# A change to a kernel

A Trainium2 kernel in raw Bass. Each change is traced through the code before it is run; then its result is given, and at the end why.

## The inputs

From the reference program:

~~~python
kernel_name = 'mk_decoder_postln_d1_seqx_r8_d112e0'
~~~

The reference program's inputs, by name, type and shape:

~~~text
x: float32 [4, 256, 128]
ctx_1024: float32 [4, 256, 128]
mask_BxSxS2_if1: int32 [4, 256, 256]
L0_attn_Wq: float32 [128, 128]
L0_attn_Wk: float32 [128, 128]
L0_attn_Wv: float32 [128, 128]
L0_attn_Wo: float32 [128, 128]
L0_attn_b_o: float32 [128]
L0_attn_rel_k_emb: float32 [65, 8]
L0_attn_rel_v_emb: float32 [65, 8]
L0_xattn_Wq: float32 [128, 128]
L0_xattn_bq: float32 [128]
L0_xattn_Wk: float32 [128, 128]
L0_xattn_bk: float32 [128]
L0_xattn_Wv: float32 [128, 128]
L0_xattn_bv: float32 [128]
L0_xattn_Wo: float32 [128, 128]
L0_xattn_bo: float32 [128]
L0_ffn_w1_w: float32 [512, 128]
L0_ffn_w1_s: float32 [512]
L0_ffn_w2_w: float32 [512, 128]
L0_ffn_w2_s: float32 [512]
L0_ffn_h1_w: float32 [512, 512]
L0_ffn_h1_s: float32 [512]
L0_ffn_h2_w: float32 [512, 512]
L0_ffn_h2_s: float32 [512]
L0_ffn_w3_w: float32 [128, 512]
L0_ffn_w3_s: float32 [128]
~~~

## The kernel

This version passes the check below. Parts that the changes do not touch are left out, as marked.

~~~python
from contextlib import ExitStack
import concourse.bass as bass
from concourse import mybir
F32 = mybir.dt.float32
BF16 = mybir.dt.bfloat16
I32 = mybir.dt.int32
ALU = mybir.AluOpType
ACT = mybir.ActivationFunctionType
AX = mybir.AxisListType
P = 128
B, S, D = 4, 256, 128
H, DK = 16, 8
G, K4 = 4, 4
PAIRS = H // 2
STACK = [(0, 0), (0, 1), (0, 2), (1, 0), (1, 1), (2, 0)]
SHIFT = len(STACK) * DK
WIDE = 128
TOK = B * S
NT = TOK // P
HID = 512
NO = HID // P
MAX_REL = 32
NREL = 2 * MAX_REL + 1
BLK = 64
WIN = [0, 32, 96, 128]
VWIN = WIN + [(w + P) % S for w in WIN]
EPS = 1e-5
NEG = -1.0e9
HALO = 384
BH = B * H
VC = DK + 1
HI, MID, LO = range(P, P + 3)
LAST, FIRST = P + 3, P + 4
WQ, WK, WV, WO = range(4)
ROW_BO, ROW_XBV, ROW_XBO, ROW_S3 = range(4)
COL_XBQ, COL_XBK, COL_S1, COL_S2, COL_H1, COL_H2 = 0, 1, 2, 2 + NO, 2 + 2 * NO, 2 + 3 * NO
def build(nc, x, xT, ctxT, mask, consts, ones, w_self, relk, relv, relv_far, w_cross, vectors, columns,
          w1, w2, h1, h2, w3, out):
    with ExitStack() as ctx:
        def sb(name, shape, dt=F32, stack=ctx):
            return stack.enter_context(nc.sbuf_tensor(name, shape, dt))
        def sem(name):
            return ctx.enter_context(nc.semaphore(name))
        ps = ctx.enter_context(nc.psum_tensor("ps", [P, 8, 512], F32))
        con = sb("con", [P, P + 8])
        ident = con[:, 0:P]
        w_sb = sb("w_sb", [P, 4, D])
        xw_sb = sb("xw_sb", [P, 4, D])
        rows = sb("rows", [P, 4, D])
        cols = sb("cols", [P, 2 + 4 * NO])
        kT = sb("kT", [P, TOK])
        v_nat = sb("v_nat", [P, NT, D])
        near = sb("near", [P, S, BH])
        rv = sb("rv", [P, P * DK + WIDE - 2 * DK])
        pvs = sb("pvs", [P, 2, BH, VC])
        half_pow = sb("half_pow", [P, NT])
        mv = sb("mv", [P, 3, NT, 2])
        rstd = sb("rstd", [P, 3, NT])
        stats = sb("stats", [P, NT, 6])
        early = ExitStack()
        table = sb("table", [P, 2 * P], BF16, stack=early)
        rvfar = sb("rvfar", [P, 4, DK], stack=early)
        q_st = sb("q_st", [P, PAIRS, 2, B, S], BF16, stack=early)
        k_st = sb("k_st", [P, 2, PAIRS, 2, 2 * S], BF16, stack=early)
        V_RUN = 2 * B * 2 * H * 2 * VC
# ... lines 66 to 73 left out
        mt = sb("mt", [3 * H, B, S], BF16, stack=early)
        with ExitStack() as projecting:
            relraw = sb("relraw", [P, 2 * P], stack=projecting)
            cut_bf = sb("cut_bf", [P, 2, 2 * P], BF16, stack=projecting)
            q_part = sb("q_part", [P, 2, 3, 512], BF16, stack=projecting)
            k_part = sb("k_part", [P, 2, 2, 3, 512], BF16, stack=projecting)
        far = sb("far", [P, 2, 512], stack=early)
        early.close()
        x_nat = sb("x_nat", [P, NT, D])
        mask_sb = sb("mask_sb", [P, NT, S], I32)
        w1_sb = sb("w1_sb", [P, HID])
        w2_sb = sb("w2_sb", [P, HID])
        h1_sb = sb("h1_sb", [P, NO, HID])
        h2_sb = sb("h2_sb", [P, NO, HID])
        w3_sb = sb("w3_sb", [P, NO, D])
        rvo = sb("rvo", [BH, S, DK])
        lsum = sb("lsum", [P, 2, BH])
        num = sb("num", [P, 2, BH, DK])
        catt = sb("catt", [P, 2, BH, DK])
        cattT = sb("cattT", [P, TOK])
        y = sb("y", [P, NT, D])
        xb = sb("xb", [P, 2, NT, D])
        xn = sb("xn", [P, 3, NT, D])
        xnT = sb("xnT", [P, 2, TOK])
        qT = sb("qT", [P, TOK])
        keep = sb("keep", [P, NT, S])
        pen = sb("pen", [P, NT, S])
        sc = sb("sc", [P, NT, S])
        smax = sb("smax", [P, NT])
        ssum = sb("ssum", [P, NT])
        srec = sb("srec", [P, NT])
        silu = sb("silu", [P, 2, 512])
        flat = near[:, :, :].rearrange("p i m -> p (i m)")
        left = flat[:, 0:2 * 512].rearrange("p (n t) -> p n t", n=2)
        at = 2 * 512
        cut = flat[:, at:at + 5 * 2 * P].rearrange("p (n u) -> p n u", n=5)
        at += 5 * 2 * P
        xT_sb = flat[:, at:at + B * HALO].rearrange("p (b j) -> p b j", b=B)
        ctx_sb = flat[:, at + B * HALO:at + B * HALO + TOK]
        hid = flat[:, 0:2 * NO * TOK].rearrange("p (l f o t) -> p l f o t", l=2, f=2, o=NO)
        at = 2 * NO * TOK
        pT = flat[:, at:at + 2 * TOK].rearrange("p (t j i) -> p t j i", t=NT, j=2)
        cT = flat[:, at + 2 * TOK:at + 3 * TOK]
        q_way = nc.dram_tensor("q_way", [2, len(STACK), D, 512], BF16, kind="Internal").ap()
        k_way = nc.dram_tensor("k_way", [2, 2, 3, D, 512], BF16, kind="Internal").ap()
        m_way = nc.dram_tensor("m_way", [B, 3, 2, PAIRS, S], BF16, kind="Internal").ap()
        ld_x = [sem(f"ld_x{n}") for n in range(2)]
        ld_table, ld_cross, ld_relv = sem("ld_table"), sem("ld_cross"), sem("ld_relv")
        ld_tail, ld_weights = sem("ld_tail"), sem("ld_weights")
        mask_used, xb_done, w3_scaled = sem("mask_used"), sem("xb_done"), sem("w3_scaled")
        proj_ready, upper_done, parts_done = sem("proj_ready"), sem("upper_done"), sem("parts_done")
# ... lines 125 to 148 left out
        xn_done, xnT_ready, xnT_copied = sem("xn_done"), sem("xnT_ready"), sem("xnT_copied")
        qT_ready, qT_copied = sem("qT_ready"), sem("qT_copied")
        xs_ready, xs_max, xs_exp = sem("xs_ready"), sem("xs_max"), sem("xs_exp")
        pT_ready, pT_copied = sem("pT_ready"), sem("pT_copied")
        cT_ready, cT_copied = sem("cT_ready"), sem("cT_copied")
        gate_ready, silu_done, gate_done = sem("gate_ready"), sem("silu_done"), sem("gate_done")
        mid1_ready, mid1_done = sem("mid1_ready"), sem("mid1_done")
        mid2_ready, mid2_done = sem("mid2_ready"), sem("mid2_done")
        ffn_ready, stored = sem("ffn_ready"), sem("stored")
        N_TABLE, N_CROSS, N_RELV, N_TAIL, N_WEIGHTS = 2, 4, 2, 4, 5
        N_Q_WAYS, N_Q_STACK = 3, 2
        N_K_WAYS, N_K_STACK = 1, 6
        CUTS = [("q", 0, 0), ("k", 1, 0), ("q", 0, 1), ("k", 1, 1), ("k", 0, 0), ("k", 0, 1)]
        Q_CUT = [CUTS.index(("q", 0, half)) for half in range(2)]
        K_CUT = [[CUTS.index(("k", side, half)) for half in range(2)] for side in range(2)]
        def heads_of(near, b, half, g):
            return near[:, half * P:(half + 1) * P, :].rearrange("p i (h b) -> p b h i", b=B)[
                :, b, K4 * g:K4 * g + K4, :]
        def units():
            for q in range(B * 2 * G):
                yield q, q // 8, q // G % 2, q % G
        Q_ZERO = 6
        REL_AFTER = [0] + [2] * 6 + [4] + [3] * 5 + [1, 0, 0]
        assert sum(REL_AFTER) == S // 8
        BANKS = ((4, 5, 0, 1), (6, 7, 2, 3))
        block = ctx.enter_context(nc.Block())
        @block.sync
        def _(sp):
            sp.dma_start(w_sb[:], w_self).then_inc(ld_x[0], 16)
            for n in range(2):
                sp.dma_start(xT_sb[:, 2 * n:2 * n + 2, :], xT[:, 2 * n:2 * n + 2, :]).then_inc(ld_x[n], 16)
            for dst, src in ((con, consts), (relraw, relk)):
                sp.dma_start(dst[:], src).then_inc(ld_table, 16)
            for dst, src in ((ctx_sb, ctxT), (xw_sb[:], w_cross), (cols[:], columns),
                             (rows[:], vectors.partition_broadcast(P))):
                sp.dma_start(dst, src).then_inc(ld_cross, 16)
            for side in range(2):
                r = side * BLK + SHIFT
                sp.dma_start(k_st[r:(side + 1) * BLK].rearrange("p f a b j -> p (f a b j)"),
                             ones.partition_broadcast(BLK - SHIFT)).then_inc(ones_placed, 16)
            sp.dma_start(rvfar[:], relv_far).then_inc(ld_relv, 16)
            slide = bass.AP(relv.tensor, 0, [[DK, P], [1, P * DK + WIDE - 2 * DK]])
            sp.dma_start(rv[:], slide).then_inc(ld_relv, 16)
            def write_parts(c):
                what, side, half = CUTS[c]
                sp.wait_ge(parts_done, c + 1)
                if what == "k":
                    sp.dma_start(k_way[side, half].rearrange("m c t -> c m t"),
                                 k_part[:, side, half]).then_inc(parts_out[c], 16)
                    return
                for part in range(3):
                    p0, n = [p for p, _ in STACK].index(part), 3 - part
                    sp.dma_start(q_way[half, p0:p0 + n].rearrange("p c t -> c p t"),
                                 q_part[:, half, part:part + 1, :].to_broadcast([P, n, 512])
                                 ).then_inc(parts_out[c], 16)
            def stack_parts(c):
                what, side, half = CUTS[c]
                sp.wait_ge(parts_out[c], 16 * (N_K_WAYS if what == "k" else N_Q_WAYS))
                if c == 0:
                    sp.wait_ge(zeros_set, 1)
                    sp.wait_ge(zeros_set_pool, 1)
                for e in range(2):
                    if what == "q":
# ... lines 212 to 233 left out
            for b in range(B):
                sp.wait_ge(negm_copied, b + 1)
                sp.dma_start(m_way[b].rearrange("m e a i -> (m e a) i"), mt[:, b, :]).then_inc(shift_out[b], 16)
                sp.wait_ge(shift_out[b], 16)
                if b == 0:
                    sp.wait_ge(rel_ready, S // 8)
                for e in range(2):
                    r = e * BLK + SHIFT
                    sp.dma_start(q_st[r:r + 3, :, e, b, :], m_way[b, :, e]).then_inc(shift_placed[b], 16)
            sp.wait_ge(pv_done, 4 * 8)
            for f in range(2):
                sp.dma_start(x_nat[:, 4 * f:4 * f + 4, :],
                             x.rearrange("(b f p) d -> f p b d", f=2, p=P)[f]).then_inc(ld_tail, 16)
                sp.dma_start(mask_sb[:, 4 * f:4 * f + 4, :],
                             mask.rearrange("(b f p) j -> f p b j", f=2, p=P)[f]).then_inc(ld_tail, 16)
            for dst, src in ((w1_sb[:], w1), (w2_sb[:], w2),
                             (h1_sb[:], h1.rearrange("(k p) o -> p k o", p=P)),
                             (h2_sb[:], h2.rearrange("(k p) o -> p k o", p=P)),
                             (w3_sb[:], w3.rearrange("(k p) o -> p k o", p=P))):
                sp.dma_start(dst, src).then_inc(ld_weights, 16)
            for f in range(2):
                sp.wait_ge(xn_done, 2 * NT + 4 * f + 4)
                sp.dma_start(out.rearrange("(b f p) d -> f p b d", f=2, p=P)[f],
                             xn[:, 2, 4 * f:4 * f + 4, :]).then_inc(stored, 16)
            sp.wait_ge(stored, 16 * 2)
        @block.tensor
        def _(pe):
            mm, turn = nc.tensor.matmul, nc.tensor.transpose
            for n in range(4):
                if n % 2 == 0:
                    pe.wait_ge(ld_x[n // 2], 16 * (2 - n // 2))
                mm(ps[:, n, :], w_sb[:, (WQ, WK)[n % 2], :], xT_sb[:, n // 2 * 2:n // 2 * 2 + 2, 0:S],
                   start=True, stop=True).then_inc(proj_ready, 1)
            pe.wait_ge(ld_cross, 16 * N_CROSS)
            for n in range(2):
                mm(ps[:, 6 + n, :], xw_sb[:, WK, :], ctx_sb[:, n * 512:(n + 1) * 512],
                   start=True, stop=True).then_inc(kT_ready, 1)
            for n in range(2 * B):
                b, side = n // 2, n % 2
# ... lines 273 to 321 left out
            def turn_maxima(b):
                pe.wait_ge(negm_done, b + 1)
                for half in range(2):
                    last = turn(ps[0:3 * H, 2, half * P:(half + 1) * P], negm_st[:, half, b, :], ident)
                last.then_inc(negm_turned, 1)
# ... lines 327 to 348 left out
            def vw_run(b, side, half, h):
                at = (((b * 2 + side) * 2 + half) * H + h) * 2 * VC
                return vw[:, at:at + WIDE]
# ... lines 352 to 391 left out
            values(*before)
            def relative_values(job):
                if job >= 4:
                    pe.wait_ge(relv_even, job - 3)
                    pe.wait_ge(relv_odd, job - 3)
                for e in range(16):
                    n = 16 * job + e
                    o = 2 * n - WIN[2 * n // BLK]
                    r0 = (P - 2 - o) * DK
                    last = mm(ps[:, job % 4, e * 2 * DK:e * 2 * DK + WIDE],
                              near[:, 2 * n:2 * n + 2, :].rearrange("p i m -> p (i m)"),
                              rv[:, r0:r0 + WIDE], start=True, stop=True)
                last.then_inc(relv_ready, 1)
            def turn_relative_values(f):
                pe.wait_ge(relv_even, 4 * f + 4)
                pe.wait_ge(relv_odd, 4 * f + 4)
                for d in range(DK):
                    last = turn(ps[:, BANKS[f][0], d * BH:(d + 1) * BH], rvo[:, f * P:(f + 1) * P, d],
                                con[0:BH, 0:BH])
                last.then_inc(relv_turned, 1)
            def turn_heads(f):
                pe.wait_ge(catt_done, f + 1)
                for b in range(B):
                    last = turn(ps[:, BANKS[f][1], b * P:(b + 1) * P],
                                catt[:, f, b * H:(b + 1) * H, :].rearrange("p h d -> p (h d)"), ident)
                last.then_inc(cattT_ready, 1)
            def attention_out(f):
                pe.wait_ge(cattT_copied, f + 1)
                for b in range(B):
                    t = 4 * f + b
                    last = mm(ps[:, BANKS[f][0], b * D:(b + 1) * D], cattT[:, t * P:(t + 1) * P], w_sb[:, WO, :],
                              start=True, stop=True)
                last.then_inc(att_ready, 1)
            def turn_x(layer, f):
                for b in range(B):
                    t = 4 * f + b
                    pe.wait_ge(xn_done, NT * layer + t + 1)
                    last = turn(ps[:, BANKS[f][1 + layer], b * P:(b + 1) * P], xn[:, layer, t, :], ident)
                last.then_inc(xnT_ready, 1)
            def cross_q(f):
                pe.wait_ge(xnT_copied, f + 1)
                mm(ps[:, BANKS[f][0], :], xw_sb[:, WQ, :], xnT[:, 0, f * 512:(f + 1) * 512],
                   start=True, stop=True).then_inc(qT_ready, 1)
            def cross_scores(f):
                pe.wait_ge(relv_even, 4 * f + 4 + 2 * (1 - f))
                pe.wait_ge(relv_odd, 4 * f + 4 + 2 * (1 - f))
                pe.wait_ge(qT_copied, f + 1)
                for b in range(B):
                    t = 4 * f + b
                    last = mm(ps[:, BANKS[f][2 + b // 2], b % 2 * S:(b % 2 + 1) * S], qT[:, t * P:(t + 1) * P],
                              kT[:, b * S:(b + 1) * S], start=True, stop=True)
                    if b % 2:
                        last.then_inc(xs_ready, 1)
            def turn_probabilities(f):
                for b in range(B):
                    t = 4 * f + b
                    pe.wait_ge(xs_exp, t + 1)
                    for jh in range(2):
                        last = turn(ps[:, BANKS[f][b // 2], (b % 2 * 2 + jh) * P:(b % 2 * 2 + jh + 1) * P],
                                    sc[:, t, jh * P:(jh + 1) * P], ident)
                    if b % 2:
                        last.then_inc(pT_ready, 1)
            def cross_values(f):
                pe.wait_ge(xv_biased, 2)
                for b in range(B):
                    pe.wait_ge(pT_copied, 2 * f + b // 2 + 1)
                    for jh in range(2):
                        last = mm(ps[:, BANKS[f][2], b * P:(b + 1) * P], v_nat[:, 2 * b + jh, :],
                                  pT[:, 4 * f + b, jh, :], start=(jh == 0), stop=(jh == 1))
                last.then_inc(cT_ready, 1)
            def cross_out(f):
                pe.wait_ge(cT_copied, f + 1)
                for b in range(B):
                    t = 4 * f + b
                    last = mm(ps[:, BANKS[f][3], b * D:(b + 1) * D], cT[:, t * P:(t + 1) * P], xw_sb[:, WO, :],
                              start=True, stop=True)
                last.then_inc(xatt_ready, 1)
            def gate(f, o):
                if f == 0 and o == 0:
                    pe.wait_ge(ld_weights, 16 * N_WEIGHTS)
                if o == 0:
                    pe.wait_ge(xnT_copied, 3 + f)
                if o >= 2:
                    pe.wait_ge(gate_done, 4 * f + o - 1)
                for e, w in ((0, w1_sb), (1, w2_sb)):
                    last = mm(ps[:, BANKS[f][o % 2 * 2 + e], :], w[:, o * P:(o + 1) * P],
                              xnT[:, 1, f * 512:(f + 1) * 512], start=True, stop=True)
                last.then_inc(gate_ready, 1)
            def hidden(layer, f, o):
                w, given, ready = ((h1_sb, gate_done, mid1_ready), (h2_sb, mid1_done, mid2_ready))[layer]
                pe.wait_ge(given, NO * (f + 1))
                for k in range(NO):
                    last = mm(ps[:, BANKS[f][o], :], w[:, k, o * P:(o + 1) * P],
                              hid[:, layer, f, k, :], start=(k == 0), stop=(k == NO - 1))
                last.then_inc(ready, 1)
            def network_out(f):
                if f == 0:
                    pe.wait_ge(w3_scaled, 1)
                pe.wait_ge(mid2_done, NO * (f + 1))
                for b in range(B):
                    for k in range(NO):
                        last = mm(ps[:, BANKS[f][0], b * D:(b + 1) * D], hid[:, 0, f, k, b * P:(b + 1) * P],
                                  w3_sb[:, k, :], start=(k == 0), stop=(k == NO - 1))
                last.then_inc(ffn_ready, 1)
            for job in range(5):
                relative_values(job)
            turn_relative_values(0)
            relative_values(5)
# ... lines 500 to 539 left out
        def _(act):
            run = nc.scalar.activation
            act.wait_ge(ld_table, 16 * N_TABLE)
            for half in range(2):
                act.wait_ge(proj_ready, 2 * half + 1)
                run(q_part[:, half, 0, :], ps[:, 2 * half, :], ACT.Copy).then_inc(upper_done, 1)
                act.wait_ge(proj_ready, 2 * half + 2)
                for side, bias in ((1, con[:, FIRST:FIRST + 1]), (0, con[:, LAST:LAST + 1])):
                    run(k_part[:, side, half, 0, :], ps[:, 2 * half + 1, :], ACT.Identity,
                        bias=bias).then_inc(upper_done, 1)
            act.wait_ge(ld_cross, 16 * N_CROSS)
            for n in range(2):
                act.wait_ge(kT_ready, n + 1)
                run(kT[:, n * 512:(n + 1) * 512], ps[:, 6 + n, :], ACT.Identity,
                    bias=cols[:, COL_XBK:COL_XBK + 1]).then_inc(kT_copied, 1)
            act.wait_ge(ones_set, 1)
            for n in range(2 * B):
                b, side = n // 2, n % 2
                act.wait_ge(v_ready, n + 1)
                for half in range(2):
                    last = run(vw_at[:, b, side, half, :, :, 0:DK].rearrange("p h e d -> p e h d"),
# ... lines 561 to 563 left out
            for n in range(2):
                act.wait_ge(xv_ready, n + 1)
                run(v_nat[:, 4 * n:4 * n + 4, :].rearrange("p t d -> p (t d)"), ps[:, 4 + n, :],
                    ACT.Copy).then_inc(xv_copied, 1)
            def copy_maxima(b):
                act.wait_ge(negm_turned, b + 1)
                run(mt[:, b, :], ps[0:3 * H, 2, 0:S], ACT.Copy).then_inc(negm_copied, 1)
            for n in range(S // 8):
                if n == sum(REL_AFTER[:2 * G]):
                    copy_maxima(0)
                act.wait_ge(rel_ready, n + 1)
                run(near[:, 8 * n:8 * n + 8, :].rearrange("p i m -> p (i m)"), ps[:, 6 + n % 2, :],
                    ACT.Copy).then_inc(rel_copied, 1)
            for q, b, half, g in units():
                act.wait_ge(far_ready, q + 1)
                if q >= 2:
                    act.wait_ge(pv_done, q - 1)
                run(far[:, q % 2, :], ps[:, 5 + q % 2, :], ACT.Exp, scale=float(DK) ** -0.5).then_inc(exp_far, 1)
                if q % 8 == 0 and b + 1 < B:
                    copy_maxima(b + 1)
                act.wait_ge(near_added, q + 1)
                tile = heads_of(near, b, half, g)
                run(tile, tile, ACT.Exp, scale=float(DK) ** -0.5).then_inc(exp_near, 1)
            def odd_values(job):
                act.wait_ge(relv_ready, job + 1)
                run(rvo[:, 32 * job + 1:32 * (job + 1):2, :],
                    ps[BH:P, job % 4, 0:32 * DK].rearrange("p (i e d) -> p i e d", e=2, d=DK)[:, :, 0, :],
                    ACT.Copy).then_inc(relv_odd, 1)
            def copy_half(to, f, bank, ready, count, done, bias=None):
                act.wait_ge(ready, count)
                o, i = to[:, f * 512:(f + 1) * 512], ps[:, BANKS[f][bank], :]
                if bias is None:
                    run(o, i, ACT.Copy).then_inc(done, 1)
                else:
                    run(o, i, ACT.Identity, bias=bias).then_inc(done, 1)
            def copy_heads(f):
                copy_half(cattT, f, 1, cattT_ready, f + 1, cattT_copied)
            def copy_x(layer, f):
                copy_half(xnT[:, layer, :], f, 1 + layer, xnT_ready, 2 * layer + f + 1, xnT_copied)
            def copy_q(f):
                copy_half(qT, f, 0, qT_ready, f + 1, qT_copied, cols[:, COL_XBQ:COL_XBQ + 1])
            def cross_exp(f):
                for t in range(4 * f, 4 * f + 4):
                    act.wait_ge(xs_max, t // 2 + 1)
                    run(sc[:, t, :], sc[:, t, :], ACT.Exp, bias=smax[:, t:t + 1],
                        accum_out=ssum[:, t:t + 1]).then_inc(xs_exp, 1)
            def copy_probabilities(f):
                for n in range(2):
                    act.wait_ge(pT_ready, 2 * f + n + 1)
                    t = 4 * f + 2 * n
                    run(pT[:, t:t + 2, :, :].rearrange("p t j i -> p (t j i)"), ps[:, BANKS[f][n], :],
                        ACT.Copy).then_inc(pT_copied, 1)
            def copy_context(f):
                copy_half(cT, f, 2, cT_ready, f + 1, cT_copied)
            def silu_gate(f, o):
                n = NO * f + o
                act.wait_ge(gate_ready, n + 1)
                if n >= 2:
                    act.wait_ge(gate_done, n - 1)
                run(silu[:, n % 2, :], ps[:, BANKS[f][o % 2 * 2], :], ACT.Silu,
                    scale=cols[:, COL_S1 + o:COL_S1 + o + 1]).then_inc(silu_done, 1)
            def gelu(layer, f, o):
                ready, done, c = ((mid1_ready, mid1_done, COL_H1), (mid2_ready, mid2_done, COL_H2))[layer]
                act.wait_ge(ready, NO * f + o + 1)
                run(hid[:, 1 - layer, f, o, :], ps[:, BANKS[f][o], :], ACT.Gelu,
                    scale=cols[:, c + o:c + o + 1]).then_inc(done, 1)
            for job in range(5):
                odd_values(job)
            copy_heads(0)
            for job in range(5, 8):
                odd_values(job)
            copy_x(0, 0)
# ... lines 636 to 660 left out
        def _(pool):
            nc.gpsimd.memset(vw[:], 1.0).then_inc(ones_set, 1)
            nc.gpsimd.memset(q_st[:, Q_ZERO:].rearrange("p a e b i -> p (a e b i)").bitcast(F32), 0.0
                             ).then_inc(zeros_set_pool, 1)
            nc.gpsimd.memset(half_pow[:], -0.5).then_inc(pool_step, 1)
            pool.wait_ge(ld_relv, 16 * N_RELV)
            for b in range(B):
# ... lines 668 to 680 left out
            pool.wait_ge(pool_step, 1)
            def reciprocal_deviation(layer, f):
                n = 2 * layer + f
                pool.wait_ge(ln_var, n + 1)
                r = rstd[:, layer, 4 * f:4 * f + 4]
                nc.gpsimd.tensor_scalar(r, mv[:, layer, 4 * f:4 * f + 4, 1], EPS, None, ALU.add
                                        ).then_inc(pool_step, 1)
                pool.wait_ge(pool_step, 2 + n)
                nc.gpsimd.tensor_tensor(r, r, half_pow[:, 4 * f:4 * f + 4], ALU.pow).then_inc(ln_rstd, 1)
            pool.wait_ge(ld_cross, 16 * N_CROSS)
            pool.wait_ge(ld_tail, 16 * N_TAIL)
            nc.gpsimd.tensor_tensor(xb[:, 0], x_nat[:], rows[:, ROW_BO:ROW_BO + 1, :].to_broadcast([P, NT, D]),
                                    ALU.add).then_inc(xb_done, 1)
            for f in range(2):
                t = slice(4 * f, 4 * f + 4)
                nc.gpsimd.tensor_scalar(pen[:, t, :], mask_sb[:, t, :], 0.0, NEG, ALU.is_equal, ALU.mult
                                        ).then_inc(mask_used, 1)
                pool.wait_ge(mask_used, 2 * f + 1)
                nc.gpsimd.tensor_scalar(keep[:, t, :], pen[:, t, :], 0.0, None, ALU.is_equal
                                        ).then_inc(mask_used, 1)
            pool.wait_ge(ld_weights, 16 * N_WEIGHTS)
            nc.gpsimd.tensor_tensor(w3_sb[:], w3_sb[:], rows[:, ROW_S3:ROW_S3 + 1, :].to_broadcast([P, NO, D]),
                                    ALU.mult).then_inc(w3_scaled, 1)
            for f in range(2):
                reciprocal_deviation(0, f)
# ... lines 706 to 714 left out
        def _(dve):
            v = nc.vector
            steps = [0]
            def settle(ins):
                steps[0] += 1
                ins.then_inc(dve_step, 1)
                dve.wait_ge(dve_step, steps[0])
            def col(c):
                return con[:, c:c + 1]
            v.memset(q_st[:, 0:Q_ZERO].rearrange("p a e b i -> p (a e b i)").bitcast(F32), 0.0).then_inc(zeros_set, 1)
            def cut_parts(whole, rest, parts):
                settle(v.tensor_copy(parts[0], whole))
                settle(v.tensor_tensor(rest, whole, parts[0], ALU.subtract))
                settle(v.tensor_copy(parts[1], rest))
                return v.tensor_tensor(parts[2], rest, parts[1], ALU.subtract)
            def cut_projection(c):
                what, side, half = CUTS[c]
                if what == "q":
                    dve.wait_ge(upper_done, 3 * half + 1)
                    parts = [q_part[:, half, m, :] for m in range(3)]
                    settle(v.tensor_tensor(left[:, c % 2, :], ps[:, 2 * half, :], parts[0], ALU.subtract))
                else:
                    dve.wait_ge(upper_done, 3 * half + 3)
                    parts = [k_part[:, side, half, m, :] for m in range(3)]
                    settle(v.scalar_tensor_tensor(left[:, c % 2, :], ps[:, 2 * half + 1, :], col((LAST, FIRST)[side]),
                                                  parts[0], ALU.add, ALU.subtract))
                settle(v.tensor_copy(parts[1], left[:, c % 2, :]))
                v.tensor_tensor(parts[2], left[:, c % 2, :], parts[1], ALU.subtract).then_inc(parts_done, 1)
            def cut_table():
                settle(v.tensor_scalar(cut[:, 0, :], relraw[:], relraw[:, 0:1], None, ALU.subtract))
                settle(cut_parts(cut[:, 0, :], cut[:, 1, :], [cut_bf[:, 0, :], cut_bf[:, 1, :], cut[:, 2, :]]))
                settle(v.tensor_scalar(cut[:, 3, :], cut_bf[:, 0, :], col(HI), None, ALU.mult))
                settle(v.scalar_tensor_tensor(cut[:, 4, :], cut_bf[:, 1, :], col(MID), cut[:, 3, :], ALU.mult, ALU.add))
                v.scalar_tensor_tensor(table[:], cut[:, 2, :], col(LO), cut[:, 4, :],
                                       ALU.mult, ALU.add).then_inc(table_done, 1)
            dve.wait_ge(ld_table, 16 * N_TABLE)
            for c in range(len(CUTS)):
                cut_projection(c)
                if c == 2:
                    cut_table()
            def maxima(b, half, g):
                u = (2 * b + half) * G + g
                for pair in range(2):
                    n, h = 2 * u + pair, K4 * g + 2 * pair
                    dve.wait_ge(nat_ready, n + 1)
                    v.tensor_reduce(mq[:, half, b, h:h + 2], ps[:, n % 2, :].rearrange("p (h j) -> p h j", h=2),
                                    AX.X, ALU.max).then_inc(nat_read, 1)
                dve.wait_ge(dist_ready, u + 1)
                v.tensor_reduce(mr[:, half, b, K4 * g:K4 * g + K4],
                                ps[:, 2, 0:K4 * 66].rearrange("p (h r) -> p h r", h=K4),
                                AX.X, ALU.max).then_inc(dist_read, 1)
            def shift(b):
                dve.wait_ge(dist_read, 8 * (b + 1))
                settle(v.scalar_tensor_tensor(negm[:, :, b, :], mq[:, :, b, :], -1.0, mr[:, :, b, :],
                                              ALU.mult, ALU.subtract))
                st = [negm_st[:, :, b, m * H:(m + 1) * H].rearrange("p f (e a) -> p f a e", e=2) for m in range(3)]
                def by_pair(t):
                    return t.rearrange("p f (a e) -> p f a e", e=2)
# ... lines 773 to 777 left out
                settle(v.tensor_copy(st[2], by_pair(negm[:, :, b, :])))
                dve.nop().then_inc(negm_done, 1)
            def add_relative(q, b, half, g):
                dve.wait_ge(near_ready, q + 1)
                if q == 0:
                    dve.wait_ge(rel_copied, S // 8)
                tile = heads_of(near, b, half, g)
                v.tensor_tensor(tile, ps[:, 3 + q % 2, :].rearrange("p (k i) -> p k i", k=K4), tile,
                                ALU.add).then_inc(near_added, 1)
            def copy_values(q, b, half):
                dve.wait_ge(pv_done, q + 1)
                for e in range(2):
                    r = slice(e * BLK, (e + 1) * BLK)
                    last = v.tensor_copy(pvs[r, half, b * H:(b + 1) * H, :],
                                         ps[r, 7, 0:2 * VC * H].rearrange("p (h e d) -> p h e d", e=2, d=VC)[:, :, e, :])
                last.then_inc(pv_copied, 1)
# ... lines 794 to 806 left out
            copy_values(4 * 8 - 1, B - 1, 1)
            def even_values(job):
                dve.wait_ge(relv_ready, job + 1)
                v.tensor_copy(rvo[:, 32 * job:32 * (job + 1):2, :],
                              ps[0:BH, job % 4, 0:32 * DK].rearrange("p (i e d) -> p i e d", e=2, d=DK)[:, :, 1, :]
                              ).then_inc(relv_even, 1)
            def heads_out(f):
                dve.wait_ge(relv_turned, f + 1)
                for b in range(B):
                    turned = ps[:, BANKS[f][0], :].rearrange("p (d h b) -> p b h d", d=DK, b=B)[:, b]
                    last = v.tensor_tensor(num[:, f, b * H:(b + 1) * H, :], turned,
                                           pvs[:, f, b * H:(b + 1) * H, 0:DK], ALU.add)
                settle(last)
                v.tensor_tensor(catt[:, f], num[:, f], lsum[:, f, :].unsqueeze(2).to_broadcast([P, BH, DK]),
                                ALU.mult).then_inc(catt_done, 1)
            def norm(layer, f):
                ready, bank, base = ((att_ready, 0, xb[:, 0]), (xatt_ready, 3, xb[:, 1]),
                                     (ffn_ready, 0, xn[:, 1]))[layer]
                t0 = slice(4 * f, 4 * f + 4)
                if layer == 0:
                    dve.wait_ge(xb_done, 1)
                if layer == 1:
                    dve.wait_ge(xb_done, 2 + f)
                    dve.wait_ge(xs_exp, 4 * f + 4)
                    settle(v.reciprocal(srec[:, t0], ssum[:, t0]))
                dve.wait_ge(ready, f + 1)
                src = ps[:, BANKS[f][bank], :].rearrange("p (t d) -> p t d", t=4)
                if layer == 1:
                    for b in range(B):
                        t = 4 * f + b
                        last = v.scalar_tensor_tensor(y[:, t, :], src[:, b, :], srec[:, t:t + 1], base[:, t, :],
                                                      ALU.mult, ALU.add)
                else:
                    last = v.tensor_tensor(y[:, t0, :], src, base[:, t0, :], ALU.add)
                settle(last)
                for t in range(4 * f, 4 * f + 4):
                    last = v.bn_stats(stats[:, t, :], y[:, t, :])
                settle(last)
                for t in range(4 * f, 4 * f + 4):
                    last = v.bn_aggr(mv[:, layer, t, :], stats[:, t, :])
                last.then_inc(ln_var, 1)
                dve.wait_ge(ln_rstd, 2 * layer + f + 1)
                for t in range(4 * f, 4 * f + 4):
                    v.tensor_scalar(xn[:, layer, t, :], y[:, t, :], mv[:, layer, t, 0:1],
                                    rstd[:, layer, t:t + 1], ALU.subtract, ALU.mult).then_inc(xn_done, 1)
            def mask_scores(f):
                dve.wait_ge(mask_used, 2 * f + 2)
                for n in range(2):
                    dve.wait_ge(xs_ready, 2 * f + n + 1)
                    two = slice(4 * f + 2 * n, 4 * f + 2 * n + 2)
                    settle(v.scalar_tensor_tensor(
                        sc[:, two, :], ps[:, BANKS[f][2 + n], :].rearrange("p (t j) -> p t j", t=2),
                        float(D) ** -0.5, keep[:, two, :], ALU.mult, ALU.mult))
                    settle(v.tensor_tensor(sc[:, two, :], sc[:, two, :], pen[:, two, :], ALU.add))
                    v.tensor_reduce(smax[:, two], sc[:, two, :], AX.X, ALU.max, negate=True).then_inc(xs_max, 1)
            def gated(f, o):
                n = NO * f + o
                dve.wait_ge(silu_done, n + 1)
                v.scalar_tensor_tensor(hid[:, 0, f, o, :], ps[:, BANKS[f][o % 2 * 2 + 1], :],
                                       cols[:, COL_S2 + o:COL_S2 + o + 1], silu[:, n % 2, :],
                                       ALU.mult, ALU.mult).then_inc(gate_done, 1)
            dve.wait_ge(pv_copied, 2 * B)
            for job in range(5):
                even_values(job)
                if job == 0:
                    settle(v.reciprocal(lsum[:], pvs[:, :, :, DK]))
            heads_out(0)
            even_values(5)
            even_values(6)
            norm(0, 0)
            even_values(7)
            heads_out(1)
            mask_scores(0)
            norm(0, 1)
            norm(1, 0)
            mask_scores(1)
            for o in range(NO):
                gated(0, o)
            norm(1, 1)
            for o in range(NO):
                gated(1, o)
            norm(2, 0)
            norm(2, 1)
def kernel(**inputs):
    import ml_dtypes
    import numpy as np
    import concourse.bacc as bacc
    from concourse.bass_utils import run_bass_kernel_spmd
    a = {k.replace("L0_", ""): np.asarray(v) for k, v in inputs.items()}
    tokens = a["x"].reshape(TOK, D)
    around = [j % S for j in range(HALO)]
    clipped = [min(max(u - (P - 1), -MAX_REL), MAX_REL) + MAX_REL for u in range(2 * P + WIDE // DK)]
    far_rows = [[(0 if (w + P) + c >= S else NREL - 1) for w in WIN] for c in range(P)]
    consts = np.zeros((P, P + 8), np.float32)
    consts[:, :P] = np.eye(P, dtype=np.float32)
    consts[:, LAST] = np.repeat(a["attn_rel_k_emb"][-1], H)
    consts[:, FIRST] = np.repeat(a["attn_rel_k_emb"][0], H)
    for r in range(P):
        if r % BLK < SHIFT:
            consts[r, HI + STACK[r % BLK // DK][1]] = 1
    def columns(s):
        return s.reshape(-1, P).T
    def side_by_side(*weights):
        return np.stack([a[w].T for w in weights], 1)
    order = np.arange(D).reshape(PAIRS, 2, DK).transpose(2, 1, 0).reshape(-1)
    w_self = side_by_side("attn_Wq", "attn_Wk", "attn_Wv", "attn_Wo")
    w_self[:, :WV] = w_self[:, :WV, order]
    arrays = dict(
        x=tokens, xT=a["x"].transpose(2, 0, 1)[:, :, around],
        ctxT=a["ctx_1024"].reshape(TOK, D).T, mask=a["mask_BxSxS2_if1"].reshape(TOK, S),
        consts=consts, ones=np.ones(PAIRS * B * 2 * S, ml_dtypes.bfloat16),
        w_self=w_self,
        relk=np.tile(a["attn_rel_k_emb"][clipped[:2 * P]].T, (H, 1)),
        relv=a["attn_rel_v_emb"][clipped], relv_far=a["attn_rel_v_emb"][far_rows],
        w_cross=side_by_side("xattn_Wq", "xattn_Wk", "xattn_Wv", "xattn_Wo"),
        vectors=np.stack([a["attn_b_o"], a["xattn_bv"], a["xattn_bo"], a["ffn_w3_s"]]),
        columns=np.concatenate([columns(a[n]) for n in (
            "xattn_bq", "xattn_bk", "ffn_w1_s", "ffn_w2_s", "ffn_h1_s", "ffn_h2_s")], 1),
        w1=a["ffn_w1_w"].T, w2=a["ffn_w2_w"].T, h1=a["ffn_h1_w"].T, h2=a["ffn_h2_w"].T, w3=a["ffn_w3_w"].T)
    arrays = {k: np.ascontiguousarray(v) for k, v in arrays.items()}
    nc = bacc.Bacc("TRN2", target_bir_lowering=False, num_devices=1)
    ap = {k: nc.dram_tensor("in_" + k, v.shape, mybir.dt.from_np(v.dtype), kind="ExternalInput").ap()
          for k, v in arrays.items()}
    result = nc.dram_tensor("out", (TOK, D), F32, kind="ExternalOutput").ap()
    build(nc, *(ap.get(n) for n in (
        "x", "xT", "ctxT", "mask", "consts", "ones", "w_self", "relk", "relv", "relv_far",
        "w_cross", "vectors", "columns", "w1", "w2", "h1", "h2", "w3")), result)
    r = run_bass_kernel_spmd(nc, [{"in_" + k: v for k, v in arrays.items()}], core_ids=[0])
    return r.results[0]["out"].reshape(B, S, D)
~~~

## The check

Each version is built for the chip and then run in the instruction-level simulator with its race detector on. The run must end, and the outputs must be finite and agree with the reference within bounds. A version can fail by a data race, a semaphore race, a deadlock, NaN or inf, wrong values, a read of memory that it has not written, or a refusal by the build. The simulator fills memory that was never written with NaN and refuses most reads of bytes that still belong to an earlier tile.

## Change 1, to the kernel above

~~~diff
--- before.py
+++ after.py
@@ -3,6 +3,7 @@
 from concourse import mybir
 F32 = mybir.dt.float32
 BF16 = mybir.dt.bfloat16
+F32R = mybir.dt.float32r
 I32 = mybir.dt.int32
 ALU = mybir.AluOpType
 ACT = mybir.ActivationFunctionType
@@ -26,6 +27,7 @@
 VWIN = WIN + [(w + P) % S for w in WIN]
 EPS = 1e-5
 NEG = -1.0e9
+PASSES = [(0, 0), (0, 1), (1, 0)]
 HALO = 384
 BH = B * H
 VC = DK + 1
@@ -50,7 +52,6 @@
         cols = sb("cols", [P, 2 + 4 * NO])
         kT = sb("kT", [P, TOK])
         v_nat = sb("v_nat", [P, NT, D])
-        near = sb("near", [P, S, BH])
         rv = sb("rv", [P, P * DK + WIDE - 2 * DK])
         pvs = sb("pvs", [P, 2, BH, VC])
         half_pow = sb("half_pow", [P, NT])
@@ -78,31 +79,37 @@
             q_part = sb("q_part", [P, 2, 3, 512], BF16, stack=projecting)
             k_part = sb("k_part", [P, 2, 2, 3, 512], BF16, stack=projecting)
         far = sb("far", [P, 2, 512], stack=early)
+        with ExitStack() as big:
+            near = sb("near", [P, S, BH], stack=big)
+        with ExitStack() as big:
+            hid = sb("hid", [P, 2, 2, 2, NO, 512], F32R, stack=big)
         early.close()
-        x_nat = sb("x_nat", [P, NT, D])
+        xb = sb("xb", [P, 2, NT, D])
         mask_sb = sb("mask_sb", [P, NT, S], I32)
-        w1_sb = sb("w1_sb", [P, HID])
-        w2_sb = sb("w2_sb", [P, HID])
-        h1_sb = sb("h1_sb", [P, NO, HID])
-        h2_sb = sb("h2_sb", [P, NO, HID])
+        W_ALL = 2 * HID + 2 * NO * HID
+        with ExitStack() as whole:
+            w_whole = sb("w_whole", [P, W_ALL], stack=whole)
+        w_part = [sb("w_lower", [P, W_ALL], F32R)]
+        w_part.insert(0, sb("w_upper", [P, W_ALL], F32R))
+        W1, W2, H1, H2 = 0, HID, 2 * HID, 2 * HID + NO * HID
         w3_sb = sb("w3_sb", [P, NO, D])
-        rvo = sb("rvo", [BH, S, DK])
         lsum = sb("lsum", [P, 2, BH])
-        num = sb("num", [P, 2, BH, DK])
         catt = sb("catt", [P, 2, BH, DK])
         cattT = sb("cattT", [P, TOK])
         y = sb("y", [P, NT, D])
-        xb = sb("xb", [P, 2, NT, D])
         xn = sb("xn", [P, 3, NT, D])
-        xnT = sb("xnT", [P, 2, TOK])
-        qT = sb("qT", [P, TOK])
+        x2T = sb("x2T", [P, 2, TOK], F32R)
+        xnT = [catt[:].rearrange("p f m d -> p (f m d)"), cattT]
+        qT = cattT
         keep = sb("keep", [P, NT, S])
-        pen = sb("pen", [P, NT, S])
+        pen = mask_sb[:].bitcast(F32)
         sc = sb("sc", [P, NT, S])
+        rvo = sc[0:BH].rearrange("p t j -> p (t j)").rearrange("p (i d) -> p i d", d=DK)
         smax = sb("smax", [P, NT])
         ssum = sb("ssum", [P, NT])
         srec = sb("srec", [P, NT])
         silu = sb("silu", [P, 2, 512])
+        gelu_out = sc[:].rearrange("p t j -> p (t j)").rearrange("p (o t) -> p o t", o=NO)
         flat = near[:, :, :].rearrange("p i m -> p (i m)")
         left = flat[:, 0:2 * 512].rearrange("p (n t) -> p n t", n=2)
         at = 2 * 512
@@ -110,8 +117,8 @@
         at += 5 * 2 * P
         xT_sb = flat[:, at:at + B * HALO].rearrange("p (b j) -> p b j", b=B)
         ctx_sb = flat[:, at + B * HALO:at + B * HALO + TOK]
-        hid = flat[:, 0:2 * NO * TOK].rearrange("p (l f o t) -> p l f o t", l=2, f=2, o=NO)
-        at = 2 * NO * TOK
+        at = 3 * NO * TOK
+        hid3 = flat[:, 0:NO * TOK].rearrange("p (f o t) -> p f o t", f=2, o=NO)
         pT = flat[:, at:at + 2 * TOK].rearrange("p (t j i) -> p t j i", t=NT, j=2)
         cT = flat[:, at + 2 * TOK:at + 3 * TOK]
         q_way = nc.dram_tensor("q_way", [2, len(STACK), D, 512], BF16, kind="Internal").ap()
@@ -152,6 +159,7 @@
         pT_ready, pT_copied = sem("pT_ready"), sem("pT_copied")
         cT_ready, cT_copied = sem("cT_ready"), sem("cT_copied")
         gate_ready, silu_done, gate_done = sem("gate_ready"), sem("silu_done"), sem("gate_done")
+        gate_read, x2_cut, mid1_cut, weights_cut = sem("gate_read"), sem("x2_cut"), sem("mid1_cut"), sem("weights_cut")
         mid1_ready, mid1_done = sem("mid1_ready"), sem("mid1_done")
         mid2_ready, mid2_done = sem("mid2_ready"), sem("mid2_done")
         ffn_ready, stored = sem("ffn_ready"), sem("stored")
@@ -242,13 +250,13 @@
                     sp.dma_start(q_st[r:r + 3, :, e, b, :], m_way[b, :, e]).then_inc(shift_placed[b], 16)
             sp.wait_ge(pv_done, 4 * 8)
             for f in range(2):
-                sp.dma_start(x_nat[:, 4 * f:4 * f + 4, :],
+                sp.dma_start(xb[:, 0, 4 * f:4 * f + 4, :],
                              x.rearrange("(b f p) d -> f p b d", f=2, p=P)[f]).then_inc(ld_tail, 16)
                 sp.dma_start(mask_sb[:, 4 * f:4 * f + 4, :],
                              mask.rearrange("(b f p) j -> f p b j", f=2, p=P)[f]).then_inc(ld_tail, 16)
-            for dst, src in ((w1_sb[:], w1), (w2_sb[:], w2),
-                             (h1_sb[:], h1.rearrange("(k p) o -> p k o", p=P)),
-                             (h2_sb[:], h2.rearrange("(k p) o -> p k o", p=P)),
+            for dst, src in ((w_whole[:, W1:W2], w1), (w_whole[:, W2:H1], w2),
+                             (w_whole[:, H1:H2].rearrange("p (k o) -> p k o", k=NO), h1.rearrange("(k p) o -> p k o", p=P)),
+                             (w_whole[:, H2:].rearrange("p (k o) -> p k o", k=NO), h2.rearrange("(k p) o -> p k o", p=P)),
                              (w3_sb[:], w3.rearrange("(k p) o -> p k o", p=P))):
                 sp.dma_start(dst, src).then_inc(ld_weights, 16)
             for f in range(2):
@@ -430,7 +438,7 @@
                 last.then_inc(xnT_ready, 1)
             def cross_q(f):
                 pe.wait_ge(xnT_copied, f + 1)
-                mm(ps[:, BANKS[f][0], :], xw_sb[:, WQ, :], xnT[:, 0, f * 512:(f + 1) * 512],
+                mm(ps[:, BANKS[f][0], :], xw_sb[:, WQ, :], xnT[0][:, f * 512:(f + 1) * 512],
                    start=True, stop=True).then_inc(qT_ready, 1)
             def cross_scores(f):
                 pe.wait_ge(relv_even, 4 * f + 4 + 2 * (1 - f))
@@ -468,21 +476,26 @@
                 last.then_inc(xatt_ready, 1)
             def gate(f, o):
                 if f == 0 and o == 0:
-                    pe.wait_ge(ld_weights, 16 * N_WEIGHTS)
+                    pe.wait_ge(weights_cut, 1)
                 if o == 0:
-                    pe.wait_ge(xnT_copied, 3 + f)
+                    pe.wait_ge(x2_cut, f + 1)
                 if o >= 2:
-                    pe.wait_ge(gate_done, 4 * f + o - 1)
-                for e, w in ((0, w1_sb), (1, w2_sb)):
-                    last = mm(ps[:, BANKS[f][o % 2 * 2 + e], :], w[:, o * P:(o + 1) * P],
-                              xnT[:, 1, f * 512:(f + 1) * 512], start=True, stop=True)
+                    pe.wait_ge(gate_read, 4 * f + o - 1)
+                for e, w in ((0, W1), (1, W2)):
+                    for n, (m, a) in enumerate(PASSES):
+                        last = mm(ps[:, BANKS[f][o % 2 * 2 + e], :], w_part[m][:, w + o * P:w + (o + 1) * P],
+                                  x2T[:, a, f * 512:(f + 1) * 512], start=(n == 0), stop=(n == 2))
                 last.then_inc(gate_ready, 1)
             def hidden(layer, f, o):
-                w, given, ready = ((h1_sb, gate_done, mid1_ready), (h2_sb, mid1_done, mid2_ready))[layer]
-                pe.wait_ge(given, NO * (f + 1))
+                w, given, ready = ((H1, gate_done, mid1_ready), (H2, mid1_cut, mid2_ready))[layer]
                 for k in range(NO):
-                    last = mm(ps[:, BANKS[f][o], :], w[:, k, o * P:(o + 1) * P],
-                              hid[:, layer, f, k, :], start=(k == 0), stop=(k == NO - 1))
+                    c = w + k * HID + o * P
+                    pe.wait_ge(given, NO * f + k + 1)
+                    if k == 0 and f == 0 and o == 0:
+                        pe.wait_ge(weights_cut, 2 + layer)
+                    for n, (m, a) in enumerate(PASSES):
+                        last = mm(ps[:, BANKS[f][o], :], w_part[m][:, c:c + P], hid[:, layer, f, a, k, :],
+                                  start=(k == 0 and n == 0), stop=(k == NO - 1 and n == 2))
                 last.then_inc(ready, 1)
             def network_out(f):
                 if f == 0:
@@ -490,7 +503,7 @@
                 pe.wait_ge(mid2_done, NO * (f + 1))
                 for b in range(B):
                     for k in range(NO):
-                        last = mm(ps[:, BANKS[f][0], b * D:(b + 1) * D], hid[:, 0, f, k, b * P:(b + 1) * P],
+                        last = mm(ps[:, BANKS[f][0], b * D:(b + 1) * D], hid3[:, f, k, b * P:(b + 1) * P],
                                   w3_sb[:, k, :], start=(k == 0), stop=(k == NO - 1))
                 last.then_inc(ffn_ready, 1)
             for job in range(5):
@@ -599,7 +612,7 @@
             def copy_heads(f):
                 copy_half(cattT, f, 1, cattT_ready, f + 1, cattT_copied)
             def copy_x(layer, f):
-                copy_half(xnT[:, layer, :], f, 1 + layer, xnT_ready, 2 * layer + f + 1, xnT_copied)
+                copy_half(xnT[layer], f, 1 + layer, xnT_ready, 2 * layer + f + 1, xnT_copied)
             def copy_q(f):
                 copy_half(qT, f, 0, qT_ready, f + 1, qT_copied, cols[:, COL_XBQ:COL_XBQ + 1])
             def cross_exp(f):
@@ -625,7 +638,10 @@
             def gelu(layer, f, o):
                 ready, done, c = ((mid1_ready, mid1_done, COL_H1), (mid2_ready, mid2_done, COL_H2))[layer]
                 act.wait_ge(ready, NO * f + o + 1)
-                run(hid[:, 1 - layer, f, o, :], ps[:, BANKS[f][o], :], ACT.Gelu,
+                if layer == 0 and f == 1:
+                    act.wait_ge(mid1_cut, o + 1)
+                dst = gelu_out[:, o, :] if layer == 0 else hid3[:, f, o, :]
+                run(dst, ps[:, BANKS[f][o], :], ACT.Gelu,
                     scale=cols[:, c + o:c + o + 1]).then_inc(done, 1)
             for job in range(5):
                 odd_values(job)
@@ -689,7 +705,7 @@
                 nc.gpsimd.tensor_tensor(r, r, half_pow[:, 4 * f:4 * f + 4], ALU.pow).then_inc(ln_rstd, 1)
             pool.wait_ge(ld_cross, 16 * N_CROSS)
             pool.wait_ge(ld_tail, 16 * N_TAIL)
-            nc.gpsimd.tensor_tensor(xb[:, 0], x_nat[:], rows[:, ROW_BO:ROW_BO + 1, :].to_broadcast([P, NT, D]),
+            nc.gpsimd.tensor_tensor(xb[:, 0], xb[:, 0], rows[:, ROW_BO:ROW_BO + 1, :].to_broadcast([P, NT, D]),
                                     ALU.add).then_inc(xb_done, 1)
             for f in range(2):
                 t = slice(4 * f, 4 * f + 4)
@@ -814,10 +830,10 @@
                 dve.wait_ge(relv_turned, f + 1)
                 for b in range(B):
                     turned = ps[:, BANKS[f][0], :].rearrange("p (d h b) -> p b h d", d=DK, b=B)[:, b]
-                    last = v.tensor_tensor(num[:, f, b * H:(b + 1) * H, :], turned,
+                    last = v.tensor_tensor(catt[:, f, b * H:(b + 1) * H, :], turned,
                                            pvs[:, f, b * H:(b + 1) * H, 0:DK], ALU.add)
                 settle(last)
-                v.tensor_tensor(catt[:, f], num[:, f], lsum[:, f, :].unsqueeze(2).to_broadcast([P, BH, DK]),
+                v.tensor_tensor(catt[:, f], catt[:, f], lsum[:, f, :].unsqueeze(2).to_broadcast([P, BH, DK]),
                                 ALU.mult).then_inc(catt_done, 1)
             def norm(layer, f):
                 ready, bank, base = ((att_ready, 0, xb[:, 0]), (xatt_ready, 3, xb[:, 1]),
@@ -859,17 +875,39 @@
                         float(D) ** -0.5, keep[:, two, :], ALU.mult, ALU.mult))
                     settle(v.tensor_tensor(sc[:, two, :], sc[:, two, :], pen[:, two, :], ALU.add))
                     v.tensor_reduce(smax[:, two], sc[:, two, :], AX.X, ALU.max, negate=True).then_inc(xs_max, 1)
+            def cut_in_two(whole, upper, lower):
+                settle(v.tensor_copy(upper, whole))
+                return v.tensor_tensor(lower, whole, upper, ALU.subtract)
+            def cut_weights(c0, c1):
+                return cut_in_two(w_whole[:, c0:c1], w_part[0][:, c0:c1], w_part[1][:, c0:c1])
+            def cut_x(f):
+                dve.wait_ge(xnT_copied, 3 + f)
+                t = slice(f * 512, (f + 1) * 512)
+                cut_in_two(xnT[1][:, t], x2T[:, 0, t], x2T[:, 1, t]).then_inc(x2_cut, 1)
             def gated(f, o):
                 n = NO * f + o
                 dve.wait_ge(silu_done, n + 1)
-                v.scalar_tensor_tensor(hid[:, 0, f, o, :], ps[:, BANKS[f][o % 2 * 2 + 1], :],
-                                       cols[:, COL_S2 + o:COL_S2 + o + 1], silu[:, n % 2, :],
-                                       ALU.mult, ALU.mult).then_inc(gate_done, 1)
+                both = silu[:, n % 2, :]
+                v.scalar_tensor_tensor(both, ps[:, BANKS[f][o % 2 * 2 + 1], :],
+                                       cols[:, COL_S2 + o:COL_S2 + o + 1], both,
+                                       ALU.mult, ALU.mult).then_inc(gate_read, 1)
+                dve.wait_ge(gate_read, n + 1)
+                cut_in_two(both, hid[:, 0, f, 0, o, :], hid[:, 0, f, 1, o, :]).then_inc(gate_done, 1)
+            def cut_hidden(f, o):
+                dve.wait_ge(mid1_done, NO * f + o + 1)
+                cut_in_two(gelu_out[:, o, :], hid[:, 1, f, 0, o, :], hid[:, 1, f, 1, o, :]).then_inc(mid1_cut, 1)
             dve.wait_ge(pv_copied, 2 * B)
             for job in range(5):
                 even_values(job)
                 if job == 0:
                     settle(v.reciprocal(lsum[:], pvs[:, :, :, DK]))
+                    dve.wait_ge(ld_weights, 16 * N_WEIGHTS)
+                    cut_weights(W1, H1).then_inc(weights_cut, 1)
+                else:
+                    c = H1 + (job - 1) * 2 * HID
+                    last = cut_weights(c, c + 2 * HID)
+                    if job % 2 == 0:
+                        last.then_inc(weights_cut, 1)
             heads_out(0)
             even_values(5)
             even_values(6)
@@ -880,11 +918,17 @@
             norm(0, 1)
             norm(1, 0)
             mask_scores(1)
+            cut_x(0)
             for o in range(NO):
                 gated(0, o)
             norm(1, 1)
+            cut_x(1)
+            for o in range(NO):
+                cut_hidden(0, o)
             for o in range(NO):
                 gated(1, o)
+            for o in range(NO):
+                cut_hidden(1, o)
             norm(2, 0)
             norm(2, 1)
 def kernel(**inputs):
~~~

### Trace

1. Hunks in order.
 - `F32R` and `PASSES` are added.
 - `near` leaves the permanent area. It is now allocated after `far` under a `big` stack that closes at once, and `hid` (F32R) is then allocated the same way.
 - `xb` moves up, and `x_nat`, `num`, `qT` and the old `xnT` go. `w_whole`/`w_lower` share bytes and `w_upper` follows. `pen` lies on `mask_sb`, and `rvo` and `gelu_out` lie on `sc`.
 - `hid3`, `pT` and `cT` are views of `near`.
 - Semaphores `gate_read`, `x2_cut`, `mid1_cut` and `weights_cut` are new.
 - SP loads `xb[:, 0]` and `w_whole`.
 - PE runs three passes in `gate` and `hidden`; `network_out` reads `hid3`.
 - ACT `gelu` gets new targets.
 - Pool adds in place in `xb`.
 - DVE gains the cuts, and `gated` is split in two.

2. Where does `near` lie now? After `mt`, the `projecting` stack allocates, in bytes per partition from its base:
 - `relraw` 256 x 4 = 1024, at 0..1024.
 - `cut_bf` 2 x 256 x 2 = 1024, at 1024..2048.
 - `q_part` 2 x 3 x 512 x 2 = 6144, at 2048..8192.
 - `k_part` 2 x 2 x 3 x 512 x 2 = 12288, at 8192..20480.

 The `with` ends, so those bytes are free. `far` takes 2 x 512 x 4 = 4096, at 0..4096. `near = sb("near", [P, S, BH], stack=big)` comes next, at 4096..69632. It therefore covers all but the first 2048 bytes of `q_part` and all of `k_part`. Before the change `near` was allocated in the permanent group, ahead of `early`, and shared bytes with none of them.

3. Is `near` idle while the parts are live? No. The views taken from `flat` serve the projection phase itself:
 - `left = flat[:, 0:2 * 512]` is near 0..4096, which is base 4096..8192.
 - `cut` is near 4096..9216, which is base 8192..13312.
 - `xT_sb` is 4 x 384 x 4 = 6144 bytes at near 9216, which is base 13312..19456.
 - `ctx_sb` starts at base 19456.

 All four are read while `q_part` and `k_part` are in use.

4. First trip of `cut_projection`, c = 0, ("q", 0, 0). DVE does `dve.wait_ge(upper_done, 3 * half + 1)`, a wait for 1, then writes `left[:, 0, :]`, base 4096..6144. In `q_part` those are bytes 2048..4096. Half 0 fills 0..3072, so `left` covers half 0 part 2 (2048..3072) and half 1 part 0 (3072..4096).

5. Who else touches half 1 part 0? ACT does `run(q_part[:, half, 0, :], ps[:, 2 * half, :], ACT.Copy).then_inc(upper_done, 1)` with half = 1, after `act.wait_ge(proj_ready, 2 * half + 1)`, which is 3. PE alone supplies `proj_ready`, and ACT waits for nothing from DVE here. DVE's write of `left[0]` and its two following reads need only `upper_done` 1, the first ACT copy, while the half 1 copy is the fourth ACT increment. Nothing orders the two writes of bytes 3072..4096. The Trainium skill states that engines run in parallel and synchronise only through semaphores, so this is a race on every schedule.

6. Are there ordered clobbers too? c = 1 waits for `upper_done` 3, so `k_part[:, 0, 0, 0]` (base 8192..9216) is written by then. After c = 2, `cut_table` writes `cut[:, 0, :]`, which is exactly base 8192..9216. At c = 4, ("k", 0, 0), DVE subtracts `parts[0]` from that place and SP's `write_parts(4)` copies it to `k_way`. The upper part would be a relative-key table. This is a value fault, independent of the race.

7. Does the input survive? ACT's `k_part[:, 1, 0, 0]` is at `k_part` byte 6144, base 14336..15360. Inside `xT_sb` that is bytes 1024..2048: batch 0 columns 256..383 and batch 1 columns 0..127. The projections n = 0, 1 read batch 1 columns 0..127 and finish before `proj_ready` 2, so those reads are safe. Later readers of `xT_sb` (the self values) are left out, so nothing is claimed for them.

8. Does the later layout reach `near` again? Late buffers before `silu` add up thus: `xb` 8192, `mask_sb` 8192, `w_lower` and `w_upper` 40960, `w3_sb` 2048, `lsum` 512, `catt` and `cattT` 8192, `y` 4096, `xn` 12288, `x2T` 8192, `keep` 8192, `sc` 8192, small ones 96, in all 109152. The printed early buffers before `near` include `q_st` and `k_st` at 65536, with `table`, `rvfar`, `mt` and `far` adding 6784. The rest (`vw`, the maxima) is in left-out lines, so an overlap of `sc` with `near` stays open.

9. Is the F32R arithmetic legal? `cut_in_two` writes F32R through `tensor_copy`, then the subtraction writes the lower part. PE operands are both F32R, each output is 512 fp32 values, one bank. `start` falls only on the first of the three passes, and in `hidden` only at `k == 0 and n == 0`, so each bank has one group. This closes on those flags.

10. Is `w_lower` over `w_whole` safe? The upper copy is settled first, and the lower subtraction reads and writes the same columns element for element. The weight DMAs complete before `dve.wait_ge(ld_weights, 16 * N_WEIGHTS)`, and `weights_cut` rises to 1 after `W1..H1`, 2 after job 2 and 3 after job 4, matching PE's waits 1, 2 and 3.

11. Do `gate` waits hold? For o >= 2, `gate_read` must reach 4f + o - 1; at f = 0, o = 2 that is 1, after DVE has read the gate bank and ACT's `silu_done` preceded it. `mid1_cut` guards `gelu_out` for f = 1 with o + 1. DVE runs `cut_hidden(0, o)` before `gated(1, o)`, so ACT must run `gelu(0, 0, o)` before stalling in `silu_gate(1, 2)`. That ACT order is left out and is not guessed at.

12. Is `pen` over `mask_sb` sound? The first operation reads and writes the same 4-byte words on Pool, then `mask_used` orders the read for `keep`. `xb[:, 0]` is likewise added in place after `ld_tail`. Both close on those waits.

13. Weighing. The new address of `near` puts `left` on `q_part[:, 1, 0]` with an unordered DVE write and ACT write at the very first cut, and puts `cut` on `k_part[:, 0, 0, 0]` with certain corruption. The race comes first in time and is present on every schedule. The forecast is a data race between DVE's `left` and ACT's `q_part`, with wrong values behind it.

Verdict before the run: it fails with a data race (chance of passing: 5 in 100).

### Result

The version failed with a data race.

~~~text
RaceCondition: Single-core race (core 0)
READ(near) without proper synchronization with prior op WRITE(k_part) which is Activation instruction #2, but this READ is only synchronized with Activation instructions through #0.
Prior Instruction I-2167 : ACT Activation wait:S[proj_ready]>=2 out=[dt.bfloat16@k_part_set+3072:[[6144, 128], [1, 512]]] in=[dt.float32@ps_set+512:[[4096, 128], [1, 512]], dt.float32@con_set+132:[[136, 128], [1, 1]], 1, 0] func=ActivationFunctionType.Identity  update:S[upper_done]++1
Current Instruction I-169 :  PE Matmult out=[dt.float32@ps_set+2688:[[4096, 128], [1, 128]]] in=[dt.float32@w_sb_set+256:[[512, 128], [1, 128]], dt.float32@near_set+2464:[[16384, 128], [1, 128]]] start_tensor_calc=True stop_tensor_calc=True tile_size=(128, 128) tile_position=(0, 0) 
~~~

## Trying a fix

Steps 2, 3 and 7 found this fault. ACT #2 writes `k_part_set+3072`, base 14336..15360. The WV matmul reads `near_set+2464`, base 13952..14464, so 128 bytes are shared. PE covers ACT only through #0. `near` needs its own bytes, back among the permanent tensors, with `hid` over it.

~~~diff
--- before.py
+++ after.py
@@ -53,4 +53,7 @@
         kT = sb("kT", [P, TOK])
         v_nat = sb("v_nat", [P, NT, D])
+        with ExitStack() as big:
+            near = sb("near", [P, S, BH], stack=big)
+        hid = sb("hid", [P, 2, 2, 2, NO, 512], F32R)
         rv = sb("rv", [P, P * DK + WIDE - 2 * DK])
         pvs = sb("pvs", [P, 2, BH, VC])
@@ -80,8 +83,4 @@
             k_part = sb("k_part", [P, 2, 2, 3, 512], BF16, stack=projecting)
         far = sb("far", [P, 2, 512], stack=early)
-        with ExitStack() as big:
-            near = sb("near", [P, S, BH], stack=big)
-        with ExitStack() as big:
-            hid = sb("hid", [P, 2, 2, 2, NO, 512], F32R, stack=big)
         early.close()
         xb = sb("xb", [P, 2, NT, D])
~~~

`hid` holds the 65536 bytes of `near` before `early` opens, so no projection or late buffer can reach them. Permanent tensors come to 90152 bytes per partition and late ones, `silu` included, to 113248. Their sum of 203400 fits about 212,800. The views on `near` keep their intended overlap with `hid`. The remaining risk is the left-out PE and ACT order around `gelu_out` and `cut_hidden`, which the first fault may have hidden. A pass is likely. Chance of passing: 88 in 100.

The patched version failed with a data race.

~~~text
PsumBankConflict: PSUM bank conflict (core 0): PE WRITE(ps) and the earlier Activation READ(ps) both use PSUM bank 4, partitions 0-31, and nothing orders them: the earlier instruction is Activation instruction #157 and engine PE is only synchronized with Activation instructions through #156. Two engines may not access one 2048-byte PSUM bank within the same 32-partition quadrant at the same time, reads included and whether or not their bytes overlap (here partitions 0-127 on Activation and 0-127 on PE): the bank is one single-ported RAM per partition and the hardware does not arbitrate. On trn2 the NEFF runs to completion and NRT reports TRAINIUM_NC_ERROR_TYPE_PSUM_COLLISION (NRT_EXEC_COMPLETED_WITH_ERR, code 1004), a colliding read can return corrupted data and a colliding Activation or DVE write is mostly dropped; measured for every pairing of a PE write, an Activation read or write and a DVE read or write in one block, clean across quadrants and across banks. Order the two with a semaphore wait, or put them on different banks. (neuron-cc's scheduler fences such pairs, in a pass co
~~~

### A second try, on top of the first

The first race is gone, and a second one that it hid now shows: PE writes bank 4 while ACT #157 reads it, with PE synchronised through #156. `gate(0, 2)` fills `BANKS[0][0]`, bank 4, and `silu_gate(0, 2)` reads it. `hidden(0, 0, 0)` starts on bank 4, and the change let its k = 0 matmul go at `gate_done` 1 instead of 4. `gate(0, 3)` waited for `gate_read` 2, which covers ACT only through `silu_gate(0, 1)`; #157 is likely the next silu. Layer 0 must wait for `gate_done` 4f + 3, which follows the third silu. At f = 1 bank 6 has the same slip, and the same line mends it. For o = 1 to 3, PE has already waited for 4f + 4. In layer 1, `mid1_cut` k + 1 already follows the `gelu` read of bank o = 0.

~~~diff
--- before.py
+++ after.py
@@ -490,5 +490,5 @@
                 for k in range(NO):
                     c = w + k * HID + o * P
-                    pe.wait_ge(given, NO * f + k + 1)
+                    pe.wait_ge(given, NO * f + max(k, 2 * (1 - layer)) + 1)
                     if k == 0 and f == 0 and o == 0:
                         pe.wait_ge(weights_cut, 2 + layer)
~~~

Layer 0 now waits for counts 3, 3, 3, 4 past 4f, so the first write of bank 4 or 6 follows its last silu read. Layer 1 keeps 1, 2, 3, 4. The same call already needed count 4 before its end, so no new deadlock can arise. What remains is the left-out order of PE and ACT, on which the reuse of `sc` and the place of `cut_hidden` rest. A pass is likely. Chance of passing: 87 in 100.

The patched version passed the check.

The run confirms both repairs together and both fault places as mended; the line's f = 1 half was not tested alone, and the patched version was not run on a chip. It cures the faults. "must wait for `gate_done` 4f + 3" is too strict: `silu_done` 4f + 3 would order that read, without DVE's cut. Numbering #157 was a marked guess at left-out lines, and so is taking `hidden(0, f, 0)` as the first `hidden` call of its half, after `gate(f, 3)`.

## Why change 1 failed

Bytes taken from a closed stack are free only once their last user has finished, unless that user itself reads and writes them element for element as in step 10, and data of two buffers needed at the same time need separate bytes. The first message names the missing order between PE's read and ACT's write. Ordering the read after that write would not mend it, because PE would then read `k_part` values in place of `xT_sb`. Separate bytes protected these lines before the change.

The second run shows a second fault, with its own rule, which that message and the Trainium skill give: two engines may not access one PSUM bank in the same quadrant at once, reads included, so a PE write needs an order after the earlier read. In layer 0, data for k = 0 being ready does not show that the bank's last silu read is over. Before the change `pe.wait_ge(given, NO * (f + 1))` stood ahead of the first matmul and covered every gate read of that half.

A chip could give wrong values for the first fault too (not run): the Trainium skill calls unsynchronised access to the same memory a real hazard, and bf16 parts could overwrite inputs still needed.

The trace in hindsight. The forecast was right. Steps 2 and 3 decided it. Step 13 is false on the pair: "between DVE's `left` and ACT's `q_part`"; the message names PE's read of `near` and ACT's `k_part` write. Step 5's pair is a real overlap that the run did not report.

Step 7 had the bytes of the reported write and their place inside `xT_sb`, and left the self-value readers open because their lines are left out; the message settles that doubt. So "found this fault" in the first try says too much: the steps had the overlap, and the message supplied the read. The faults of steps 5 and 6, and the overlap of `sc` with `near` that step 8 left open, cannot arise in the patched version, where `near` and `hid` have bytes of their own.

Missed: step 9 looked at the `start` flags and step 11 at the waits of `gate`, but neither asked who still reads `BANKS[f][0]` when `hidden(0, f, 0)` begins. The second run showed that race.

To carry over. When a scratch buffer moves to another allocation stack, list every view of it and each view's first and last use, and compare its byte range with whatever those bytes held before, including readers that start late. When a wait is split into smaller counts, check what else the full count ordered, such as the last read of the PSUM bank about to be written.
